# A change to a kernel

A Trainium2 kernel in raw Bass. Each change is traced through the code before it is run; then its result is given, and at the end why.

## The kernel

This version passes the check below. Parts that the changes do not touch are left out, as marked.

~~~python
from contextlib import ExitStack
import concourse.bass as bass
from concourse import mybir
F32, BF16, I32, I16 = mybir.dt.float32, mybir.dt.bfloat16, mybir.dt.int32, mybir.dt.int16
ALU, ACT, AX = mybir.AluOpType, mybir.ActivationFunctionType, mybir.AxisListType
P = 128
D = 256
KC = D // P
HEADS = 8
HD = D // HEADS
EPS = 1e-5
NEG = -1e30
FAR = 1_000_000.0
ACC = D + HEADS
KV = 2 * D
STATE = ACC + HEADS
SLOT = 4
R = 3
UN = 7
# ... lines 20 to 25 stand in the diff
LEVELS = COLS + P.bit_length() - 1
NODES = 8192
class Count:
    def __init__(self, sem, start=0):
        self.sem, self.base = sem, start
    def of(self, i, u, per=UN):
        return self.base + (i * per + (u + 1))
    def close(self, n):
        self.base += n
class Chain:
    def __init__(self, eng, sem):
        self.eng, self.sem, self.base = eng, sem, 0
    def inc(self, ins):
        ins.then_inc(self.sem, 1)
        self.base += 1
        return self.base
    def link(self, ins):
        self.eng.wait_ge(self.sem, self.inc(ins))
# ... lines 44 to 60 left out
def gnn_kernel(nc, x, src, dst, wp1, bp1, wm1, bm1, wm2, bm2, wm3, bm3, g2, b2, g3, b3,
               wq, bq, wk, bk, wv, bv, wo, bo, out):
    N, E = x.shape[0], src.shape[0]
    NT = -(-N // P)
    NT = -(-NT // UN) * UN
    TAIL = N - (NT - 1) * P
    NB = -(-(-(-E // P)) // J)
    NB = -(-NB // UB) * UB
    CH = NB * J
    LASTE = E - (P - 1) * CH
    EMPTY = P * CH
    PAD = NT * P - 1
    RP = -(-(-(-(E + (SLOT - 1) * N) // SLOT)) // P)
    NBA = -(-(-(-RP // R)) // UB) * UB
# ... lines 75 to 92 stand in the diff
        return bass.AP(tensor=v.tensor, offset=v.offset, ap=[[0, n], [1, v.shape[0]]])
    with ExitStack() as top:
# ... lines 95 to 97 left out
        def sb(stack, name, shape, dt=F32):
            names[name] = names.get(name, 0) + 1
            return stack.enter_context(nc.sbuf_tensor(f"{name}_{names[name]}", shape, dt))
        def sem(name):
            return top.enter_context(nc.semaphore(name))
        X = sb(top, "X", [P, NT, D])
        src_ix = sb(top, "src_ix", [P, CH + 2 * J], I32)
# ... lines 105 to 107 left out
        row_node = sb(top, "row_node", [P, RP + UB * R], I32)
        ident = sb(top, "ident", [P, P])
        node_ix = sb(top, "node_ix", [P, NT], I32)
        node_ix2 = sb(top, "node_ix2", [P, NT], I32)
        fix_ix = sb(top, "fix_ix", [P, C], I32)
# ... lines 113 to 119 stand in the diff
        sd = sb(top, "sd", [P, UN])
        rstd = sb(top, "rstd", [P, NT])
        nmr = sb(top, "nmr", [P, NT])
        rows_upto = sb(top, "rows_upto", [P, NT])
        rows_own = sb(top, "rows_own", [P, NT])
        trio = top.enter_context(nc.psum_tensor("trio", [P, 3 * 512], F32))
        wide = top.enter_context(nc.psum_tensor("wide", [P, 3 * 512], F32))
        tail = top.enter_context(nc.psum_tensor("tail", [P, 2 * 512], F32))
        bank = [t[:, n * 512:(n + 1) * 512] for t in (trio, wide) for n in range(3)] + [tail[:, n * 512:(n + 1) * 512] for n in range(2)]
        bank = bank[0:3] + [bank[6]] + bank[3:6] + [bank[7]]
        s_const = sem("s_const")
        const_base = [11]
        s_load = sem("s_load")
        s_misc = Count(sem("s_misc"))
        s_misc2 = Count(sem("s_misc2"))
        c_stat, c_sd, c_norm, c_h, c_T, c_hT, c_mm, c_y, c_z, c_out, c_ix = (
            Count(sem(n), UN) for n in ("c_stat", "c_sd", "c_norm", "c_h", "c_T", "c_hT", "c_mm", "c_y", "c_z",
                                    "c_out", "c_ix"))
        c_keep = Count(sem("c_keep"), UN)
        counts = (c_stat, c_sd, c_norm, c_h, c_T, c_hT, c_mm, c_y, c_z, c_out, c_ix, c_keep)
# ... lines 140 to 149 stand in the diff
        chain = Chain(nc.vector, sem("chain"))
        def block():
# ... lines 152 to 163 left out
        def ps_small(u):
# ... lines 165 to 167 left out
        ones = sb(top, "ones", [P, P])
        keys_of = {w: nc.dram_tensor(f"keys{w}", [P * w + 2], I32, kind="Internal").ap() for w in (CH, RP)}
# ... lines 170 to 252 left out
            def close(self):
                s_misc2.close(32)
        def norm_stages(v, a, of_y):
            def stats(i, u):
                at = chain.inc(v.bn_stats(stat[:, u, :], of_y(i, u)))
# ... lines 258 to 260 left out
            def recip(i, u):
                v.wait_ge(c_sd.sem, c_sd.of(i, u))
                tile = bass.ds(i * UN + u, 1)
                at = chain.inc(v.reciprocal(rstd[:, tile], sd[:, u:u + 1]))
                yield
                v.wait_ge(chain.sem, at)
                v.scalar_tensor_tensor(out=nmr[:, tile], in0=mv[:, u, 0:1], scalar=-1.0,
                                       in1=rstd[:, tile], op0=ALU.mult, op1=ALU.mult).then_inc(c_norm.sem, 1)
            def sqrt(i, u):
# ... lines 270 to 276 stand in the diff
                @blk.vector
                def _(v):
                    stats, recip, _ = norm_stages(v, None, lambda i, u: X[:, i * UN + u, :])
                    def finish(i, u):
                        if isinstance(i, int) and i * UN + u == 0:
                            v.wait_ge(s_misc2.sem, loaded)
                            if begin:
                                begin(v)
# ... lines 285 to 290 stand in the diff
                        def first(i, u):
                            v.wait_ge(s_misc2.sem, loaded)
# ... lines 293 to 310 left out
                def _(pe):
                    def turn(i, u):
# ... lines 313 to 317 left out
                    def multiply(i, u):
                        pe.wait_ge(c_hT.sem, c_hT.of(i, u))
                        pe.wait_ge(c_out.sem, c_out.of(i, prior(u, PRODUCT)))
# ... lines 321 to 324 left out
                    pe.wait_ge(s_misc2.sem, loaded)
# ... lines 326 to 331 stand in the diff
                        for dest, source in now:
# ... lines 333 to 336 left out
                        def store(i, u):
                            sp.wait_ge(c_out.sem, c_out.of(i, u))
                            store_sp(sp, i, u)
                        staged(sp, NT, UN, [(7, store)])
                        for u in range(UN):
                            sp.wait_ge(s_st[u].sem, s_st[u].base + (NT // UN) * 16 * stores)
# ... lines 343 to 345 left out
            for c in (c_stat, c_sd, c_norm, c_h, c_T, c_hT, c_mm, c_out):
                c.close(NT)
# ... lines 348 to 355 stand in the diff
                    if marks:
# ... lines 357 to 372 stand in the diff
                    done = [0] * J
                    def fold(k):
                        def stage(i, b):
                            n, (j, c) = i * UB + b, divmod(k, C)
                            if k == 0:
# ... lines 378 to 397 stand in the diff
                    for k in range(J):
                        stages += [(0, fold(k))] + fillers.get(k, []) + own.get(k, [])
                    staged(v, NB, UB, stages)
                @blk.sync
                def _(sp):
                    if marks:
                        marks.sync(sp)
                    side.sync(sp)
                    def store(i, b):
                        sp.wait_ge(c_batch.sem, c_batch.of(i, b, UB))
                        sp.dma_start(hist_p[:, bass.ds((i * UB + b) * J, J), :], G[b][:, :, :]).then_inc(s_hs[b].sem, 16)
                    staged(sp, NB, UB, tiles.sync(sp) + [(0, store)])
                    for b in range(UB):
                        sp.wait_ge(s_hs[b].sem, s_hs[b].base + (NB // UB) * 16)
                @blk.tensor
                def _(pe):
                    staged(pe, NB, UB, side.tensor(pe, *tiles.tensor(pe)))
                @blk.scalar
# ... lines 416 to 422 stand in the diff
                s_hs[b].close(NB // UB * 16)
# ... lines 424 to 427 left out
        class LayerInput:
            def __init__(self, st, w, bias, from_x, to_x=None):
                self.w, self.bias, self.from_x, self.to_x = w, bias, from_x, to_x
                self.h, self.hT = sb(st, "h", [P, UB, D]), sb(st, "hT", [P, D])
                self.turned, self.product = bank[7][:, 0:D], bank[7][:, D:2 * D]
            def vector(self, v):
                def keep(i, b):
                    v.wait_ge(c_mm.sem, c_mm.of(i, b, UB))
                    v.tensor_tensor(U[:, i * UB + b, :], self.product, self.bias[:, :], ALU.add).then_inc(c_keep.sem, 1)
# ... lines 437 to 469 left out
            def close(self):
                for c in (c_T, c_hT, c_mm, c_keep):
                    c.close(NT)
                if self.from_x:
                    c_h.close(NT)
                else:
                    for b in range(UB):
                        s_tile[b].close(len(range(b, NT, UB)) * 16)
        def is_first(i, b, k=0, first=1):
            return isinstance(i, int) and i * UB + b < first and k == 0
        def times(i, b, per, k=None):
            return i * (UB * per) + (b * per + (per if k is None else k))
        class Sort:
            def __init__(self, st):
                self.full = [sb(st, "full", [P, W]) for _ in range(2)]
# ... lines 485 to 487 left out
                self.perm = sb(st, "perm", [P, 2 * (LEVELS - COLS) - 1, P])
# ... lines 489 to 495 stand in the diff
                for k in range(1, LEVELS + 1):
# ... lines 497 to 690 left out
            def close(self):
                pass
        class Sorting:
            KEEP_AT = 4
            def __init__(self, sort):
                self.sort = sort
# ... lines 697 to 710 left out
            def close(self):
                pass
# ... lines 713 to 725 stand in the diff
                self.const0 = const_base[0]
                const_base[0] += 2
                self.need = 0
            def start_pool(self, g):
                g.iota(self.ti[:, :], [[1, SL]], base=0, channel_multiplier=0).then_inc(s_const, 1)
                g.iota(self.own_i[:, :], [[0, 1]], base=0, channel_multiplier=SL).then_inc(s_const, 1)
            def start(self, v):
                v.wait_ge(s_const, self.const0 + 2)
# ... lines 734 to 739 left out
            def pool(self, g):
                def stage(i, b):
                    n = i * UB + b
                    if n == self.LOOK:
                        g.wait_ge(self.sort.table, 16)
                        g.indirect_dma_start(self.first[:, :], None, before_row, bass.IndirectOffsetOnAxis(row_node[:, 0:1], 0)).then_inc(self.looked, 16)
                    if n == self.TAKE:
                        g.wait_ge(self.stored, 16)
                        g.wait_ge(self.found, 1)
                        g.indirect_dma_start(self.window[:, :], None, in_order, bass.IndirectOffsetOnAxis(self.at[:, 0:1], 0)).then_inc(self.taken, 16)
                return stage
            def vector(self, v):
                def find(i, b):
# ... lines 753 to 759 stand in the diff
                        if q < 0:
# ... lines 761 to 769 left out
            def aim(self, v, q):
                a, b, ti, window = (x[:, :] for x in (self.a, self.b, self.ti, self.window))
# ... lines 772 to 830 left out
            def close(self):
                pass
# ... lines 833 to 841 left out
        class RowNodes:
# ... lines 843 to 869 left out
            def tensor(self, pe):
                def count(i, u):
                    pe.wait_ge(self.made.sem, self.made.base + (i * (UN * 3) + (u + 1) * 3))
                    first = isinstance(i, int) and i * UN + u == 0
# ... lines 874 to 877 left out
            def finish(self, v):
                v.wait_ge(self.mm.sem, self.mm.base + NT)
                chain.link(v.tensor_scalar(row_node[:, 0:RP], self.total, float(PAD), None, ALU.min))
        def find_rows(degrees, sort):
# ... lines 882 to 911 stand in the diff
                    v.sem_inc(s_dve.sem, 1)
                    v.wait_ge(s_pe.sem, s_pe.base + 1)
                    for n, to in enumerate((by_dst, by_src)):
                        for half in range(2):
# ... lines 916 to 919 left out
                            else:
                                chain.inc(v.tensor_scalar(to[rows_of, :], bank[6][rows_of, cols], -1.0, None, ALU.mult))
                    v.wait_ge(chain.sem, chain.base)
# ... lines 923 to 928 stand in the diff
                        c, t = cum[k], tot[k]
# ... lines 930 to 948 left out
                        chain.link(v.tensor_scalar(c, c, float(none), float(none), ALU.add, ALU.min))
# ... lines 950 to 964 stand in the diff
            return v.tensor_tensor(made.rearrange("p (n c) -> p n c", c=chains), ident[:, :, None].to_broadcast([P, P, chains]),
                                   flags[:, None, :].to_broadcast([P, P, chains]), ALU.mult)
        def carry_max(G):
            last = G[UB - 1][:, J - C:J, :]
            ALL = P * C
            with ExitStack() as st, block() as blk:
# ... lines 971 to 973 left out
                found = G[1][:, 0:C, :]
# ... lines 975 to 979 left out
                def _(pe):
                    for k in range(KC):
                        for c in range(C):
                            pe.transpose(chains_of(bank[k][:, 0:ALL])[:, c, :], last[:, c, k * P:(k + 1) * P], ident[:, :])
                    pe.wait_ge(s_dve.sem, s_dve.base + 1)
                    pe.matmul(bank[7][:, 0:ALL], ones[:, :], made, start=True, stop=True).then_inc(s_pe.sem, 1)
                    pe.wait_ge(s_dve.sem, s_dve.base + 2)
                    for c in range(C):
                        for k in range(KC):
                            t = pe.transpose(carried[:, c, k * P:(k + 1) * P], chains_of(scanned[:, k, :])[:, c, :], ident[:, :])
                    t.then_inc(s_pe.sem, 1)
# ... lines 991 to 1007 left out
                def _(g):
                    g.wait_ge(s_dve.sem, s_dve.base + 1)
                    for c in range(C):
                        g.indirect_dma_start(found[:, c, :], None, hist, bass.IndirectOffsetOnAxis(fix_ix[:, c:c + 1], 0),
                                             bounds_check=EMPTY - 1, oob_is_err=False).then_inc(s_misc.sem, 16)
                    g.wait_ge(s_dve.sem, s_dve.base + 3)
                    for c in range(C):
                        g.indirect_dma_start(hist, bass.IndirectOffsetOnAxis(fix_ix[:, c:c + 1], 0), found[:, c, :], None,
                                             bounds_check=EMPTY - 1, oob_is_err=False).then_inc(s_misc.sem, 16)
                    g.wait_ge(s_misc.sem, m0 + 32 * C)
# ... lines 1018 to 1020 left out
        def node_gathers(blk, pool, table, width, last, nodes=None):
            @blk.gpsimd
            def _(g):
                if nodes:
                    nodes.pool(g)
                def gather(i, u):
                    g.wait_ge(c_ix.sem, c_ix.of(i, u))
                    g.wait_ge(c_T.sem, c_T.of(i - 1, u))
                    g.indirect_dma_start(pool[:, u, 0:width], None, table, bass.IndirectOffsetOnAxis(nix[:, u:u + 1], 0)).then_inc(s_gat[u].sem, 16)
                staged(g, NT, UN, [(0, gather)])
# ... lines 1031 to 1035 left out
        def combine(G, U, w, gain, bias, to_table, beside=None):
            residual = gain is not None
            with scope() as st, block() as blk:
# ... lines 1039 to 1120 left out
                if residual or to_table:
                    @blk.sync
                    def _(sp):
# ... lines 1124 to 1130 left out
                        if to_table:
                            for u in range(UN):
                                sp.wait_ge(s_st[u].sem, s_st[u].base + NT // UN * 16)
# ... lines 1134 to 1138 left out
            for u in range(UN):
                s_gat[u].close(NT // UN * 16)
                s_cur[u].close(NT // UN * 16 * residual)
# ... lines 1142 to 1155 stand in the diff
            HALF = SLOT * R // 2
            first = trio[:, 0:HALF * D].rearrange("p (k f) -> p k f", f=D)
# ... lines 1158 to 1164 stand in the diff
            with block() as blk:
                @blk.gpsimd
# ... lines 1167 to 1177 stand in the diff
                            at = (k % R * NBA + n) * SLOT + k // R
                            g.indirect_dma_start(kvs[b][:, k, :], None, kvtab, bass.IndirectOffsetOnAxis(dst_ix[:, at:at + 1], 0)).then_inc(s_eg[b].sem, 16)
                    staged(g, NBA, UB, [(0, gather)])
# ... lines 1181 to 1186 stand in the diff
                            v.wait_ge(chain.sem, at[of, n])
                    def keep(of, n, ins):
# ... lines 1189 to 1197 stand in the diff
                        def stage(i, b):
                            if half == 0:
                                v.wait_ge(c_e.sem, c_e.of(i, b, UB))
# ... lines 1201 to 1211 left out
                    def before(i, b):
                        n = i * UB + b
                        waits("top", n - 1)
                        keep("before", n, v.tensor_tensor(s[:, SLOT, :, :], state[(b - 1) % UB][:, :, ACC:STATE],
                                                          reset_of[:, :, n:n + 1].to_broadcast([P, R, HEADS]), ALU.add))
# ... lines 1217 to 1240 left out
                        keep("put_z", n, v.tensor_tensor(state[b][:, :, D:ACC], held[:, :, D:ACC], z_row[:, :, :], ALU.add))
                    def put_first(i, b):
# ... lines 1243 to 1245 left out
                    def top(i, b):
                        n = i * UB + b
                        waits("row_max", n)
                        v.wait_ge(s_hs[b].sem, s_hs[b].base + i * 16)
                        keep("top", n, v.tensor_tensor(state[b][:, :, ACC:STATE], row_max[:, :, :], s[:, SLOT, :, :], ALU.max))
                    def put_second(i, b):
                        waits("put", i * UB + b)
                        v.tensor_tensor(state[b][:, :, 0:D], held[:, :, 0:D], pairs[:, 1, :, :], ALU.add).then_inc(c_batch.sem, 1)
                    def differ(i, b):
                        waits("top", i * UB + b)
# ... lines 1256 to 1269 stand in the diff
                    staged(a, NBA, UB, [(0, bring), (1, expo)])
                @blk.sync
                def _(sp):
                    def store(i, b):
                        sp.wait_ge(c_batch.sem, c_batch.of(i, b, UB))
                        sp.dma_start(ahist_p[:, bass.ds((i * UB + b) * R, R), :], state[b][:, :, :]).then_inc(s_hs[b].sem, 16)
                    staged(sp, NBA, UB, [(0, store)])
                    for b in range(UB):
                        sp.wait_ge(s_hs[b].sem, s_hs[b].base + (NBA // UB) * 16)
# ... lines 1279 to 1295 left out
                found = sb(st, "found", [P, R, STATE])
                top_m = sb(st, "top_m", [P, R, HEADS])
                e2 = sb(st, "e2", [P, 2, R, HEADS])
                add = sb(st, "add", [P, R, ACC])
# ... lines 1300 to 1320 left out
                def _(a):
                    a.wait_ge(s_dve.sem, s_dve.base + 2)
                    a.activation(ar[:, :, :], ar[:, :, :], ACT.Exp).then_inc(c_e.sem, 1)
                    a.wait_ge(s_dve.sem, s_dve.base + 4)
                    a.activation(e2[:, :, :, :], e2[:, :, :, :], ACT.Exp).then_inc(c_e.sem, 1)
# ... lines 1326 to 1365 left out
                def _(g):
                    g.wait_ge(s_dve.sem, s_dve.base + 1)
                    for r in range(R):
                        g.indirect_dma_start(found[:, r, :], None, ahist, bass.IndirectOffsetOnAxis(row_fix_ix[:, r:r + 1], 0),
                                             bounds_check=NOROW - 1, oob_is_err=False).then_inc(s_misc.sem, 16)
                    g.wait_ge(s_dve.sem, s_dve.base + 5)
                    for r in range(R):
                        g.indirect_dma_start(ahist, bass.IndirectOffsetOnAxis(row_fix_ix[:, r:r + 1], 0), found[:, r, :], None,
                                             bounds_check=NOROW - 1, oob_is_err=False).then_inc(s_misc.sem, 16)
                    g.wait_ge(s_misc.sem, m0 + 32 * R)
# ... lines 1376 to 1403 left out
                def _(a):
                    def evac(i, u):
                        a.wait_ge(c_T.sem, c_T.of(i, u))
                        a.wait_ge(c_mm.sem, c_mm.of(i - 1, u))
                        a.activation(hT[:, u, :], ps_T(u), ACT.Copy).then_inc(c_hT.sem, 1)
                    staged(a, NT, UN, [(5, evac)])
# ... lines 1410 to 1425 left out
                def _(sp):
                    def store(i, u):
                        sp.wait_ge(c_out.sem, c_out.of(i, u))
                        sp.dma_start(out[bass.ds((i * UN + u) * P, P), :], o[:, u, :]).then_inc(s_st[u].sem, 16)
                    staged(sp, NT, UN, [(UN, store, NT - 1)])
                    sp.wait_ge(c_out.sem, c_out.of(NT // UN - 1, UN - 1))
                    sp.dma_start(out[(NT - 1) * P:N, :], o[0:TAIL, UN - 1, :]).then_inc(s_st[UN - 1].sem, 16)
                    for u in range(UN):
                        sp.wait_ge(s_st[u].sem, s_st[u].base + NT // UN * 16)
# ... lines 1435 to 1438 left out
                def _(sp):
                    sp.wait_ge(s_load, load_base[0])
        def chunks(w):
            return w.rearrange("(k p) n -> p k n", p=P)
        with scope() as l0:
# ... lines 1444 to 1468 left out
            with scope() as g:
                G = [sb(g, f"G{b}", [P, J, D]) for b in range(UB)]
                end_row, end_col = sb(g, "end_row", [P, NT]), sb(g, "end_col", [P, NT])
                sort = Sort(g)
# ... lines 1473 to 1479 left out
                with scope() as c:
                    max_pass(G, Sorting(sort), LayerInput(c, w_m2a, v_m2, False))
# ... lines 1482 to 1493 stand in the diff
            v_q, v_o, v_kv = sb(l1, "v_q", [P, D]), sb(l1, "v_o", [P, D]), sb(l1, "v_kv", [P, 2 * D])
            later = [(w_o[:, :, :], chunks(wo)), (v_o[:, :], rows(bo))]
            with scope() as t:
                as_given = sb(t, "as_given", [P, 2, KC, D])
                bias_given = sb(t, "bias_given", [P, 2, D])
                now = [(as_given[:, 0, :, :], chunks(wq)), (as_given[:, 1, :, :], chunks(wk)), (w_kv[:, :, D:2 * D], chunks(wv)),
                       (bias_given[:, 0, :], rows(bq)), (bias_given[:, 1, :], rows(bk)), (v_kv[:, D:2 * D], rows(bv))]
                okv, o = ring(t, "okv", KV), ring(t, "o")
                SC = float(HD) ** -0.5
# ... lines 1503 to 1508 stand in the diff
                                                     as_given[:, n, k, :].rearrange("p (d h) -> p h d", h=HEADS)))
# ... lines 1510 to 1512 left out
                def begin2(v):
                    chain.link(v.tensor_scalar(v_q[:, :], v_q[:, :], SC, None, ALU.mult))
                def emit2(v, i, u):
                    at = chain.inc(v.tensor_tensor(okv[:, u, 0:2 * D], ps_wide(u), v_kv[:, :], ALU.add))
                    yield
# ... lines 1518 to 1526 stand in the diff
                with scope() as q:
# ... lines 1528 to 1552 left out
~~~

## The check

Each version is built for the chip and then run in the instruction-level simulator with its race detector on. The run must end, and the outputs must be finite and agree with the reference within bounds. A version can fail by a data race, a semaphore race, a deadlock, NaN or inf, wrong values, a read of memory that it has not written, or a refusal by the build. The simulator fills memory that was never written with NaN and refuses most reads of bytes that still belong to an earlier tile.

## Change 1, to the kernel above

~~~diff
--- before.py
+++ after.py
@@ -20,6 +20,7 @@
 J = 9
 C = 3
 STEPS = J // C
+T = 3
 UB = 3
 W = 1024
 COLS = W.bit_length() - 1
@@ -75,18 +76,18 @@
     RP = NBA * R
     SL = RP * SLOT
     NOROW = P * RP
-    assert 0 < TAIL < P and 0 < LASTE < CH and PAD >= N
+    assert 0 < TAIL < P and 0 < LASTE < CH and PAD >= N and UB == T and NBA % T == 0 and NT * P >= N + T
     tab = nc.dram_tensor("tab", [NT * P, D], F32, kind="Internal").ap()
     hist = nc.dram_tensor("hist", [EMPTY + 1, D], F32, kind="Internal").ap()
     kvtab = nc.dram_tensor("kvtab", [NT * P, KV], F32, kind="Internal").ap()
     qtab = nc.dram_tensor("qtab", [NT * P, D], F32, kind="Internal").ap()
     ahist = nc.dram_tensor("ahist", [NOROW + 1, STATE], F32, kind="Internal").ap()
     in_order = nc.dram_tensor("in_order", [P * W, 1], I32, kind="Internal").ap()
-    before_row = nc.dram_tensor("before_row", [NT * P, 1], F32, kind="Internal").ap()
+    before_row = nc.dram_tensor("before_row", [NT * P, 2], F32, kind="Internal").ap()
     assert SLOT * RP * P + SL <= P * W and E <= P * W and NT * P <= NODES and N <= PAD < NODES
     tab_t = tab.rearrange("(t p) f -> t p f", p=P)
     kvtab_t = kvtab.rearrange("(t p) f -> t p f", p=P)
-    qtab_t = qtab.rearrange("(t p) f -> t p f", p=P)
+    qtab_flat = qtab.rearrange("n (f o) -> (n f) o", o=1)
     hist_p = hist[0:EMPTY, :].rearrange("(p j) f -> p j f", p=P)
     ahist_p = ahist[0:NOROW, :].rearrange("(p j) f -> p j f", p=P)
     def rows(v, n=P):
@@ -113,7 +114,10 @@
         row_fix_ix = sb(top, "row_fix_ix", [P, R], I32)
         flag = sb(top, "flag", [P, C])
         row_flag = sb(top, "row_flag", [P, R])
+        row_rank = row_node[:, 0:RP].bitcast(F32)
         eps = sb(top, "eps", [P, 1])
+        ix = sb(top, "ix", [P, UB, J], I32)
+        rank_ix = sb(top, "rank_ix", [P, NT], I32)
         nix = sb(top, "nix", [P, UN], I32)
         stat = sb(top, "stat", [P, UN, 6])
         mv = sb(top, "mv", [P, UN, 2])
@@ -140,10 +144,11 @@
         s_gat = [Count(sem(f"s_gat{u}")) for u in range(UN)]
         s_cur = [Count(sem(f"s_cur{u}")) for u in range(UN)]
         s_st = [Count(sem(f"s_st{u}")) for u in range(UN)]
+        s_put = [sem(f"s_put{u}") for u in range(UN)]
         s_tile = [Count(sem(f"s_tile{b}")) for b in range(UB)]
         s_eg = [Count(sem(f"s_eg{b}")) for b in range(UB)]
         s_hs = [Count(sem(f"s_hs{b}")) for b in range(UB)]
-        c_taken, c_batch, c_w, c_e = (Count(sem(n)) for n in ("c_taken", "c_batch", "c_w", "c_e"))
+        c_eix, c_taken, c_batch, c_w, c_e = (Count(sem(n)) for n in ("c_eix", "c_taken", "c_batch", "c_w", "c_e"))
         s_held = {"vector": sem("s_held_v"), "pool": sem("s_held_p")}
         s_pe = Count(sem("s_pe"))
         s_dve = Count(sem("s_dve"))
@@ -270,7 +275,7 @@
                 a.wait_ge(c_stat.sem, c_stat.of(i, u))
                 a.activation(sd[:, u:u + 1], mv[:, u, 1:2], ACT.Sqrt, bias=eps[:, 0:1]).then_inc(c_sd.sem, 1)
             return stats, recip, sqrt
-        def project(weights, emit, stores, store_sp, per_out, now, later, begin=None, shuffle=None):
+        def project(weights, emit, stores, store_sp, per_out, now, later, begin=None, shuffle=None, scatter=None):
             loaded = s_misc2.base + 16 * len(now)
             with scope() as st, block() as blk:
                 h, hT = ring(st, "h"), ring(st, "hT")
@@ -285,6 +290,8 @@
                         v.wait_ge(c_mm.sem, c_mm.of(i, u))
                         if stores:
                             v.wait_ge(s_st[u].sem, s_st[u].base + i * 16 * stores)
+                        if scatter:
+                            v.wait_ge(s_put[u], i * 16)
                         yield from emit(v, i, u)
                     stages = [(0, stats), (2, recip), (7, finish)]
                     if shuffle:
@@ -326,6 +333,15 @@
                     if shuffle:
                         pe.wait_ge(s_dve.sem, s_dve.base + 1)
                     staged(pe, NT, UN, [(4, turn), (6, multiply)])
+                if scatter:
+                    @blk.gpsimd
+                    def _(g):
+                        def by_rank(i, u):
+                            g.wait_ge(c_out.sem, c_out.of(i, u))
+                            scatter(g, i, u)
+                        staged(g, NT, UN, [(7, by_rank)])
+                        for u in range(UN):
+                            g.wait_ge(s_put[u], (NT // UN) * 16)
                 if stores:
                     @blk.sync
                     def _(sp):
@@ -348,8 +364,6 @@
             for c in s_st:
                 c.close((NT // UN) * 16 * stores)
         def max_pass(G, side, tiles, marks=None):
-            def edge(n, k):
-                return k % C * (CH // C) + n * STEPS + k // C
             with block() as blk:
                 @blk.gpsimd
                 def _(g):
@@ -357,16 +371,20 @@
                         marks.pool(g)
                     side.start_pool(g)
                     def gather(i, b):
-                        if i * UB + b >= 2:
-                            g.wait_ge(c_taken.sem, c_taken.of(i, b - 2, UB))
+                        g.wait_ge(c_eix.sem, c_eix.of(i, b, UB))
                         g.wait_ge(s_hs[b].sem, s_hs[b].base + i * 16)
                         for k in range(J):
-                            at = edge(i * UB + b, k)
-                            g.indirect_dma_start(G[b][:, k, :], None, tab, bass.IndirectOffsetOnAxis(src_ix[:, at:at + 1], 0)).then_inc(s_eg[b].sem, 16)
+                            g.indirect_dma_start(G[b][:, k, :], None, tab, bass.IndirectOffsetOnAxis(ix[:, b, k:k + 1], 0)).then_inc(s_eg[b].sem, 16)
                     staged(g, NB, UB, [(0, gather), (0, side.pool(g))])
                 @blk.vector
                 def _(v):
                     chain.link(v.memset(G[UB - 1][:, J - C:J, :], 0.0))
+                    def place(b, n):
+                        if n < NB:
+                            v.tensor_copy(ix[:, b, 0:J].rearrange("p (j c) -> p c j", c=C),
+                                          src_ix[:, 0:CH].rearrange("p (c s) -> p c s", c=C)[:, :, n * STEPS:(n + 1) * STEPS]).then_inc(c_eix.sem, 1)
+                    for m in range(2):
+                        place(m, m)
                     if marks:
                         marks.vector(v)
                     side.start(v)
@@ -378,20 +396,18 @@
                                 v.wait_ge(s_eg[b].sem, s_eg[b].base + (i * (16 * J) + 16 * J))
                             if k == C - 1 and n:
                                 v.wait_ge(c_batch.sem, c_batch.of(i, b - 1, UB))
-                            elif k == 2 * C - 1:
-                                v.wait_ge(c_taken.sem, c_taken.of(i, b, UB))
                             elif j or n:
                                 v.wait_ge(chain.sem, done[k - C if j else k - C + J])
                             before = G[b][:, k - C, :] if j else G[(b - 1) % UB][:, J - C + c, :]
-                            at = edge(n, k)
+                            at = c * (CH // C) + n * STEPS + j
                             ins = v.scalar_tensor_tensor(out=G[b][:, k, :], in0=before, scalar=reset[:, at:at + 1],
                                                          in1=G[b][:, k, :], op0=ALU.add, op1=ALU.max)
                             if k == J - 1:
                                 ins.then_inc(c_batch.sem, 1)
-                            elif k == C - 1:
-                                ins.then_inc(c_taken.sem, 1)
                             else:
                                 done[k] = chain.inc(ins)
+                            if k == 2 * C - 1:
+                                place((b + 2) % UB, n + 2)
                         return stage
                     fillers, own = side.vector(v), {side.KEEP_AT: tiles.vector(v)}
                     stages = []
@@ -416,7 +432,7 @@
                 def _(a):
                     fill, evac = tiles.scalar(a)
                     staged(a, NB, UB, fill + side.scalar(a, evac))
-            c_taken.close(NB)
+            c_eix.close(NB)
             c_batch.close(NB)
             for b in range(UB):
                 s_eg[b].close(NB // UB * 16 * J)
@@ -489,7 +505,7 @@
                 self.perms_all = 8 * (LEVELS - COLS) - 6
                 self.number, self.bits = sb(st, "number", [P, 1], I32), sb(st, "bits", [P, 8], I32)
                 self.sign, self.both = sb(st, "sign", [P, 8]), sb(st, "both", [P, 7])
-                self.before = sb(st, "before", [NT, P])
+                self.before = sb(st, "before", [NT, P, 2])
                 self.ready, self.swaps, self.perms, self.table = sem("sort_full"), sem("sort_swapped"), sem("sort_perms"), sem("sort_table")
                 self.need = 0
                 self.plan, t, q, made, swaps = [("signs",), ("key",)], 0, 0, 0, 0
@@ -713,13 +729,13 @@
         class Spread:
             KEEP_AT = 7
             LOOK, FIND, TAKE, BEGIN = 1, 4, 7, 14
-            def __init__(self, st, sort):
-                self.sort = sort
+            def __init__(self, st, sort, fresh):
+                self.sort, self.fresh = sort, fresh
                 self.window, self.ti = (sb(st, n, [P, SL], I32) for n in ("window", "ti"))
                 self.a, self.b = (sb(st, n, [P, SL]) for n in ("a", "b"))
                 self.c = sort.full[1][:, 0:SL]
                 self.moved = sb(st, "moved", [P, W // 2 + SL])
-                self.first = sb(st, "first", [P, 1])
+                self.first = sb(st, "first", [P, 2])
                 self.own_i, self.own, self.at = sb(st, "own_i", [P, 1], I32), sb(st, "own", [P, 1]), sb(st, "at", [P, 1], I32)
                 self.value, self.iota = trio[:, 0:SL], wide[:, 0:SL]
                 self.looked, self.found, self.stored, self.taken = (sem("spread_" + n) for n in ("looked", "found", "stored", "taken"))
@@ -753,7 +769,10 @@
                     if i * UB + b == self.FIND:
                         v.wait_ge(self.looked, 16)
                         v.wait_ge(chain.sem, self.need)
-                        v.tensor_tensor(self.at[:, :], self.first[:, :], self.own[:, :], ALU.add).then_inc(self.found, 1)
+                        v.tensor_tensor(self.at[:, :], self.first[:, 0:1], self.own[:, :], ALU.add).then_inc(self.found, 1)
+                        chain.link(v.tensor_tensor_scan(row_rank, ones[:, 0:1].to_broadcast([P, RP]), self.fresh, 0.0, ALU.mult, ALU.add))
+                        chain.link(v.tensor_tensor(self.first[:, 1:2], self.first[:, 1:2], row_rank[:, 0:1], ALU.subtract))
+                        chain.link(v.tensor_scalar(row_rank, row_rank, self.first[:, 1:2], float(NT * P - T), ALU.add, ALU.min))
                 def slot(at):
                     def stage(i, b):
                         q = 2 * (i * UB + b - self.BEGIN) + at
@@ -882,30 +901,34 @@
             HIGH, LOW = degrees.HIGH, degrees.LOW
             with ExitStack() as st, block() as blk:
                 space, parts, start = degrees.hot[:, :].bitcast(F32), [], 0
-                for size in [P, 2 * HIGH] + 14 * [NT]:
+                for size in [P, 2 * HIGH] + 18 * [NT] + [1]:
                     parts.append(space[:, start:start + size])
                     start += size
                 upto, sums, by_dst, by_src, has, ti, *sets = parts
-                ti, tot, cum, stepped = ti.bitcast(I32), sets[0:3], sets[3:6], sets[6:10]
+                ti, tot, cum, stepped, (full, rank, number, turn), total = ti.bitcast(I32), sets[0:3], sets[3:6], sets[6:10], sets[10:14], sets[14]
                 const0 = const_base[0]
-                const_base[0] += 1
+                const_base[0] += 2
                 @blk.gpsimd
                 def _(g):
                     g.affine_select(out=upto, in_=ones[:, :], compare_op=ALU.is_ge, fill=0.0, base=0,
                                     pattern=[[1, P]], channel_multiplier=-1).then_inc(s_const, 1)
+                    g.iota(number.bitcast(I32), [[P, NT]], base=0, channel_multiplier=1).then_inc(s_const, 1)
                 @blk.tensor
                 def _(pe):
                     pe.wait_ge(sort.perms, sort.perms_all)
                     pe.wait_ge(s_dve.sem, s_dve.base + 1)
                     pe.matmul(bank[6][:, 0:2 * HIGH], sort.perm[:, LOW.bit_length() - 1, :], sums, start=True, stop=True).then_inc(s_pe.sem, 1)
-                    pe.wait_ge(s_const, const0 + 1)
+                    pe.wait_ge(s_const, const0 + 2)
                     pe.wait_ge(s_dve.sem, s_dve.base + 2)
                     for k, own in enumerate((by_dst, rows_own[:, :], by_src)):
                         pe.matmul(bank[2 * k][:, 0:NT], upto, own, start=True, stop=True)
-                        m = pe.matmul(bank[2 * k + 1][:, 0:NT], ones[:, :], own, start=True, stop=True)
-                    m.then_inc(s_pe.sem, 1)
+                        pe.matmul(bank[2 * k + 1][:, 0:NT], ones[:, :], own, start=True, stop=True)
+                    pe.matmul(bank[6][:, 0:NT], upto, full, start=True, stop=True)
+                    pe.matmul(bank[7][:, 0:NT], ones[:, :], full, start=True, stop=True).then_inc(s_pe.sem, 1)
                     pe.wait_ge(s_dve.sem, s_dve.base + 3)
-                    pe.transpose(bank[7][0:NT, 0:P], cum[2], ident[:, :]).then_inc(s_pe.sem, 1)
+                    for k, of_node in enumerate((cum[2], rank)):
+                        t = pe.transpose(bank[7][0:NT, k * P:(k + 1) * P], of_node, ident[:, :])
+                    t.then_inc(s_pe.sem, 1)
                 @blk.vector
                 def _(v):
                     chain.link(v.tensor_copy(sums, degrees.sums))
@@ -923,6 +946,7 @@
                     chain.link(v.tensor_scalar(ti, by_src, SLOT - 1.0, None, ALU.add))
                     chain.link(v.tensor_scalar(ti, ti, SLOT.bit_length() - 1, None, ALU.logical_shift_right))
                     chain.link(v.tensor_copy(rows_own[:, :], ti))
+                    chain.link(v.tensor_scalar(full, rows_own[:, :], 0.0, None, ALU.is_gt))
                     v.sem_inc(s_dve.sem, 1)
                     v.wait_ge(s_pe.sem, s_pe.base + 2)
                     for k, (own, none, dest) in enumerate(((by_dst, EMPTY, node_ix), (rows_own[:, :], NOROW, node_ix2), (by_src, 0, None))):
@@ -950,15 +974,28 @@
                         chain.link(v.tensor_copy(dest[:, :], c))
                     chain.link(v.tensor_tensor(has, rows_own[:, :], rows_upto[:, :], ALU.subtract))
                     chain.link(v.scalar_tensor_tensor(out=cum[2], in0=has, scalar=float(SLOT), in1=cum[2], op0=ALU.mult, op1=ALU.add))
+                    v.wait_ge(s_const, const0 + 2)
+                    chain.inc(v.tensor_copy(has, number.bitcast(I32)))
+                    chain.link(v.tensor_copy(tot[0], bank[7][:, 0:NT]))
+                    chain.link(v.tensor_tensor_scan(turn, ones[:, 0:NT], tot[0], 0.0, ALU.mult, ALU.add))
+                    chain.inc(v.tensor_copy(total, turn[:, NT - 1:NT]))
+                    chain.link(v.tensor_tensor(rank, turn, tot[0], ALU.subtract))
+                    chain.link(v.tensor_tensor(rank, bank[6][:, 0:NT], rank, ALU.add))
+                    chain.link(v.tensor_tensor(rank, rank, full, ALU.subtract))
+                    chain.link(v.scalar_tensor_tensor(out=has, in0=has, scalar=total, in1=rank, op0=ALU.add, op1=ALU.subtract))
+                    chain.link(v.tensor_tensor(rank, rank, has, ALU.subtract))
+                    chain.link(v.tensor_tensor(rank, rank, full, ALU.mult))
+                    chain.link(v.tensor_tensor(rank, rank, has, ALU.add))
+                    chain.link(v.tensor_copy(rank_ix[:, :], rank))
                     v.sem_inc(s_dve.sem, 1)
                     divide(v, rows_upto[:, :], RP, end_row[:, :], end_col[:, :], ti, has)
                     v.wait_ge(s_pe.sem, s_pe.base + 3)
-                    chain.link(v.tensor_copy(sort.before[:, :], bank[7][0:NT, 0:P]))
+                    chain.link(v.tensor_copy(sort.before[:, :, :].rearrange("t p k -> t k p"), bank[7][0:NT, 0:2 * P].rearrange("t (k p) -> t k p", k=2)))
                     v.sem_inc(s_dve.sem, 1)
                 @blk.sync
                 def _(sp):
                     sp.wait_ge(s_dve.sem, s_dve.base + 4)
-                    sp.dma_start(before_row.rearrange("(t p) o -> t (p o)", p=P), sort.before[:, :]).then_inc(sort.table, 16)
+                    sp.dma_start(before_row.rearrange("(t p) o -> t (p o)", p=P), sort.before[:, :, :].rearrange("t p k -> t (p k)")).then_inc(sort.table, 16)
             s_dve.close(4)
             s_pe.close(3)
         def pass_flags(v, flags, made, chains):
@@ -1142,14 +1179,19 @@
                 s_st[u].close(NT // UN * 16 * to_table)
         def attention_pass(st, state, empty):
             kvs = [sb(st, f"kv{b}", [P, SLOT * R, KV]) for b in range(UB)]
-            qs = [sb(st, f"q{b}", [P, R, D]) for b in range(UB)]
+            qs = [sb(st, f"q{b}", [P, R, T, D]) for b in range(2)]
+            off = sb(st, "off", [P, RP // T, T])
             s = sb(st, "s", [P, SLOT + 1, R, HEADS])
             row_max = sb(st, "row_max", [P, R, HEADS])
             w = sb(st, "w", [P, UB, SLOT + 1, R, HEADS])
             z_row = sb(st, "z_row", [P, R, HEADS])
             pairs = sb(st, "pairs", [P, 2, R, D])
-            c_query, c_scored = sem("att_query"), sem("att_scored")
-            s_query = [sem(f"att_q{b}") for b in range(UB)]
+            c_query, c_scored, c_passed = sem("att_query"), sem("att_scored"), sem("att_passed")
+            s_query = [sem(f"att_q{b}") for b in range(2)]
+            WINDOWS = NBA // T
+            one_on = wide[:, R * D:R * D + R * WINDOWS * 2].rearrange("p (r w j) -> p r w j", r=R, j=2)
+            two_on = wide[:, R * D + R * WINDOWS * 2:R * D + R * WINDOWS * 3].rearrange("p (r w) -> p r w", r=R)
+            assert R * (D + WINDOWS * 3) <= 2 * 512
             query = wide[:, 0:R * D].rearrange("p (r f) -> p r f", f=D)
             wts = [bank[6][:, b * 128:b * 128 + (SLOT + 1) * R * HEADS].rearrange("p (e r h) -> p e r h", r=R, h=HEADS) for b in range(UB)]
             held = tail[:, 0:R * ACC].rearrange("p (r f) -> p r f", f=ACC)
@@ -1158,7 +1200,6 @@
             GATHERS = R * SLOT
             of_slot = dst_ix[:, 0:SL].rearrange("p (r n e) -> p r n e", r=R, e=SLOT)
             empty_of = empty[:, 0:SL].rearrange("p (r n e) -> p r n e", r=R, e=SLOT)
-            of_row = row_node[:, 0:RP].rearrange("p (r n) -> p r n", r=R)
             reset_of = row_reset[:, 0:RP].rearrange("p (r n) -> p r n", r=R)
             def heads(ap):
                 return ap.rearrange("p r (d h) -> p r d h", h=HEADS)
@@ -1167,11 +1208,13 @@
                 def _(g):
                     def gather(i, b):
                         n = i * UB + b
-                        if i:
-                            g.wait_ge(c_query, times(i - 1, b, 1))
-                        for r in range(R):
-                            at = r * NBA + n
-                            g.indirect_dma_start(qs[b][:, r, :], None, qtab, bass.IndirectOffsetOnAxis(row_node[:, at:at + 1], 0)).then_inc(s_query[b], 16)
+                        if b == 0:
+                            if i >= 2:
+                                g.wait_ge(c_passed, i - 1)
+                            for r in range(R):
+                                at = r * WINDOWS + i
+                                g.indirect_dma_start(qs[i % 2][:, r, :, :].rearrange("p t f -> p (t f)"), None, qtab_flat,
+                                                     bass.IndirectOffsetOnAxis(win_ix[:, at:at + 1], 0)).then_inc(s_query[i % 2], 16)
                         if i:
                             g.wait_ge(c_taken.sem, c_taken.of(i - 1, b, UB))
                         for k in range(R * SLOT):
@@ -1181,6 +1224,11 @@
                 @blk.vector
                 def _(v):
                     chain.link(v.memset(state[UB - 1][:, :, :], 0.0))
+                    ranks = row_rank.rearrange("p (w t) -> p w t", t=T)
+                    chain.link(v.tensor_tensor(off[:, :, :], ranks, ranks[:, :, 0:1].to_broadcast([P, RP // T, T]), ALU.subtract))
+                    offs = off[:, :, :].rearrange("p (r w) t -> p r w t", r=R)
+                    chain.inc(v.tensor_scalar(one_on, offs[:, :, :, 1:T], 1.0, None, ALU.is_ge))
+                    chain.link(v.tensor_scalar(two_on, offs[:, :, :, 2], 2.0, None, ALU.is_ge))
                     at = {}
                     def waits(of, n):
                         if n >= 0:
@@ -1189,9 +1237,24 @@
                         at[of, n] = chain.inc(ins)
                     def scores():
                         return s[:, 0:SLOT, :, :]
+                    def pass_on(i, b):
+                        if b == UB - 1:
+                            return
+                        q = qs[i % 2]
+                        v.wait_ge(c_query, times(i, b, 1) + 1)
+                        if b == 0:
+                            keep("query", i * UB + 1, v.copy_predicated(query, one_on[:, :, i, 0:1].bitcast(I32).to_broadcast([P, R, D]), q[:, :, 1, :]))
+                        else:
+                            chain.link(v.copy_predicated(query, one_on[:, :, i, 1:2].bitcast(I32).to_broadcast([P, R, D]), q[:, :, 1, :]))
+                            v.copy_predicated(query, two_on[:, :, i:i + 1].bitcast(I32).to_broadcast([P, R, D]), q[:, :, 2, :]).then_inc(c_passed, 1)
                     def multiply(i, b):
                         keys = kvs[b][:, :, 0:D].rearrange("p (e r) f -> p e r f", r=R)
-                        v.wait_ge(c_query, times(i, b, 1))
+                        if b == 0:
+                            v.wait_ge(c_query, times(i, b, 1))
+                        elif b == 1:
+                            waits("query", i * UB + b)
+                        else:
+                            v.wait_ge(c_passed, i + 1)
                         v.wait_ge(s_eg[b].sem, s_eg[b].base + (i * (16 * GATHERS) + 16 * GATHERS))
                         v.tensor_tensor(keys, keys, query[:, None, :, :].to_broadcast([P, SLOT, R, D]), ALU.mult).then_inc(c_scored, 1)
                     def weigh(half):
@@ -1256,14 +1319,15 @@
                         v.tensor_tensor(w[:, b, :, :, :], s[:, :, :, :], state[b][:, None, :, ACC:STATE].to_broadcast([P, SLOT + 1, R, HEADS]),
                                         ALU.subtract).then_inc(c_w.sem, 1)
                     staged(v, NBA, UB, [(0, multiply), (2, put_second), (1, weigh(0)), (0, add_up), (1, weigh(1)), (0, before), (0, block_empty), (1, hold),
-                                        (0, maximum), (1, pair), (0, top), (1, put_z), (0, differ), (1, put_first)])
+                                        (0, maximum), (0, pass_on), (1, pair), (0, top), (1, put_z), (0, differ), (1, put_first)])
                 @blk.scalar
                 def _(a):
                     def bring(i, b):
-                        a.wait_ge(s_query[b], i * (16 * R) + 16 * R)
+                        if b == 0:
+                            a.wait_ge(s_query[i % 2], (i // 2 + 1) * (16 * R))
                         if not is_first(i, b):
                             a.wait_ge(c_scored, times(i, b - 1, 1))
-                        a.activation(query, qs[b][:, :, :], ACT.Copy).then_inc(c_query, 1)
+                        a.activation(query, qs[i % 2][:, :, 0, :], ACT.Copy).then_inc(c_query, 1)
                     def expo(i, b):
                         a.wait_ge(c_w.sem, c_w.base + times(i, b, 1))
                         a.activation(wts[b], w[:, b, :, :, :], ACT.Exp).then_inc(c_e.sem, 1)
@@ -1482,12 +1546,12 @@
                 carry_max(G)
                 combine(G, U, w_m2b, v_g2, v_b2, True)
                 with scope() as c:
-                    spread = Spread(c, sort)
                     row_marks = Marks(c, row_node, RP, row_reset, row_fix_ix, row_flag, sort.perm[:, :, :].rearrange("p m f -> p (m f)"), R)
-                    max_pass(G, spread, LayerInput(c, w_m3a, v_m3, False, v_b3), row_marks)
+                    max_pass(G, Spread(c, sort, row_marks.neq[:, 0:RP]), LayerInput(c, w_m3a, v_m3, False, v_b3), row_marks)
                 carry_max(G)
                 combine(G, U, w_m3b, v_g3, None, False)
         empty = sb(top, "empty", [P, SL])
+        win_ix = sb(top, "win_ix", [P, RP // T], I32)
         with scope() as l1:
             w_q, w_o = sb(l1, "w_q", [P, KC, D]), sb(l1, "w_o", [P, KC, D])
             w_kv = sb(l1, "w_kv", [P, KC, 2 * D])
@@ -1503,6 +1567,7 @@
                 def by_head2(v):
                     chain.link(v.tensor_scalar(empty[:, :], dst_ix[:, 0:SL], 0.0, NEG, ALU.is_lt, ALU.mult))
                     chain.link(v.tensor_scalar(dst_ix[:, 0:SL], dst_ix[:, 0:SL], 0, None, ALU.max))
+                    chain.link(v.tensor_scalar(win_ix[:, :], row_rank.rearrange("p (w t) -> p w t", t=T)[:, :, 0], float(D), None, ALU.mult))
                     for n, w in enumerate((w_q[:, :, :], w_kv[:, :, 0:D])):
                         for k in range(KC):
                             chain.link(v.tensor_copy(w[:, k, :].rearrange("p (h d) -> p h d", h=HEADS),
@@ -1518,9 +1583,11 @@
                     v.wait_ge(chain.sem, at)
                     v.scalar_tensor_tensor(out=o[:, u, :], in0=ps_small(u), scalar=SC, in1=v_q[:, :], op0=ALU.mult, op1=ALU.add).then_inc(c_out.sem, 1)
                 def store2(sp, i, u):
-                    sp.dma_start(qtab_t[bass.ds(i * UN + u, 1), :, :].rearrange("a p f -> p (a f)"), o[:, u, :]).then_inc(s_st[u].sem, 16)
                     sp.dma_start(kvtab_t[bass.ds(i * UN + u, 1), :, :].rearrange("a p f -> p (a f)"), okv[:, u, :]).then_inc(s_st[u].sem, 16)
-                project([(lambda k: w_q[:, k, :], ps_small), (lambda k: w_kv[:, k, :], ps_wide)], emit2, 2, store2, 1, now, later, begin2, by_head2)
+                def scatter2(g, i, u):
+                    t = i * UN + u
+                    g.indirect_dma_start(qtab, bass.IndirectOffsetOnAxis(rank_ix[:, t:t + 1], 0), o[:, u, :], None).then_inc(s_put[u], 16)
+                project([(lambda k: w_q[:, k, :], ps_small), (lambda k: w_kv[:, k, :], ps_wide)], emit2, 1, store2, 1, now, later, begin2, by_head2, scatter2)
             all_loaded()
             with scope() as a:
                 state = [sb(a, f"state{b}", [P, R, STATE]) for b in range(UB)]
~~~

### Trace

1. Hunks in order.
- `T = 3`; asserts on `UB == T`, `NBA % T`, `NT * P >= N + T`; `before_row` gets 2 columns; `qtab_flat` is an element view of `qtab`.
- `row_rank` aliases `row_node[:, 0:RP]` as F32; new `ix`, `rank_ix`, `s_put`, `c_eix`.
- `project`: a Pool scatter with `s_put`.
- `max_pass`: indices pass through `ix`; `c_eix` replaces `c_taken`.
- `Sort.before` becomes [NT, P, 2]; `Spread` takes `fresh` and turns `row_node` into ranks.
- `find_rows`: `full`, `rank`, `number`, `turn`, `total`; banks 6 and 7; two transposes.
- `attention_pass`: windows of three query rows in `qs`, masks `one_on`/`two_on` in `wide`, `pass_on`, `c_passed`.
- Call sites: `Spread` after `Marks`, `win_ix`, `scatter2`, one store per tile.

2. Is the index copy right? `place(b, n)` puts `src_ix` column c*(CH/3)+n*3+j at `ix` column j*3+c. The old `edge(n, k)` with k=j*3+c gives the same number. `c_eix.of(i, b, UB)` is base+n+1. Places 0 and 1 come first, and fold n places n+2 while n+2 < NB. The total is NB, matching `c_eix.close(NB)`.

3. Is a slot of `ix` or `G` overwritten early? Fold 4 places batch 6 in slot 0, last read by gather 3. Fold 3 at k=0 waited for the full `s_eg[0]`, so gather 3 has landed. Gather 6 overwrites `G[0]`, whose tail columns fold 4 reads at k=0,1,2. Before the place, k=3,4,5 wait on `done[0]`, `done[1]`, `done[2]`; k=2 now increments the chain, so `done[2]` exists. k=8 uses `done[5]`, also set. The last trips place nothing. This closes.

4. Are the ranks right? `number` is 128t+p. `upto` gives inclusive counts in a tile, `turn - tot[0]` the earlier tiles, and subtracting `full` makes it exclusive. An empty node gets total+number-rank, so `rank_ix` is a permutation of NT*P slots. The scatter therefore repeats no row. Each arithmetic step is linked or covered by the next link's cumulative wait.

5. Banks 6 and 7 in `find_rows`: PE overwrites bank 6 after `s_dve` 2, when Vector has finished copying `by_dst` and `by_src` (`v.wait_ge(chain.sem, chain.base)`). Vector reads bank 7 through a link before `s_dve` 3, and only then do the transposes overwrite it. `s_pe` still gets three increments. `has` is reused by `divide` after its last rank use. Whether `degrees.hot` holds 4*NT+1 more words stands in left-out lines.

6. `before_row`: the copy lays k as the inner column, the DMA writes t by (p k), and the lookup takes two values per node into `first`. LOOK's DMA reads integer `row_node`; FIND waits `looked` for 16 before the scan overwrites the alias. `of_row` and the old query gather, the printed later readers as integers, are removed. What `Marks` keeps in `neq` is left out. If it flags a change from the previous row, the scan minus its first value plus the node's rank is right, and the clamp NT*P-3 keeps a window of three inside the table.

7. `project`: tile (i,u) waits `s_put[u]` at i*16 before rewriting `o`. The Pool scatter waits `c_out`, and the block ends on every `s_put` full count. `stores` is 1, matching the single remaining store. `win_ix` is written in `by_head2` before attention. Its largest value is below 8192*256 = 2097152, exact in fp32. The element-view gather follows the form of the `in_order` gather. This closes.

8. Query window counts: window 0 fills `qs[0]`, window 1 `qs[1]`, and window 2 waits `c_passed` 1. That increment follows the last masked copy of window 0, which waited for `c_query` 3, so the scalar read for b=2 is also done. `s_query[0]` reaches 48, then 96, and bring expects (i//2+1)*48. Window 2's increments cannot meet window 0's wait, since `c_passed` follows it.

9. Can `pass_on` deadlock? At n=0 it needs `c_query` 2, from bring 1, which waits `c_scored` 1, from multiply 0, earlier in the step. At n=4, bring 5 comes after expo 3, whose `c_w` came from differ 3 in the previous vector step. At the last window b=0 and b=1 have their successors and b=2 returns. No cycle.

10. Mask operands: `copy_predicated` takes its mask from PSUM and data from SBUF, writing PSUM. The Trainium skill's PSUM page allows one PSUM tensor input to a VectorE instruction, so this is legal. `one_on` j=0 serves row 1 and j=1 row 2; `two_on` then replaces row 2. 1.0 bitcast to I32 is nonzero.

11. Which bank holds the masks? `query` is `wide[:, 0:768]`: all of the first bank of `wide` and columns 0–255 of the second. `one_on` begins at column 768, and the assert ends both masks by 1024. Masks and the last third of `query` share the second bank, in all partitions. In steady state, is Vector's mask read kept from Scalar's query write? `pass_on` waits for the bring, and the next bring waits on `c_scored` of the multiply that follows `pass_on`. That closes for every later trip.

12. And the first trip? Vector writes the masks at block start: `chain.inc(v.tensor_scalar(one_on, ...))`, `chain.link(v.tensor_scalar(two_on, ...))`. Scalar's first instruction there is bring(0, 0): `if b == 0` it waits `s_query[0]` for 48, and `is_first` skips `c_scored`. The 48 comes from three Pool gathers, which at i=0 wait neither `c_passed` nor `c_taken`; `win_ix` dates from an earlier block. No semaphore leads from the mask writes to that activation. Bytes are disjoint, but PSUM's page says a ScalarE and a VectorE access to one bank and quadrant collide at different columns too, and must be guarded by bank.

13. Does timing save it? Vector has a memset of 816 elements, one subtraction and two compares; Scalar has three indirect gathers to wait for, so overlap may well not occur. That is latency, not an order. `multiply(0, 0)` itself waits for `bring(0, 0)`, so it does not order the mask writes before that bring.

14. Space: `qs` grows from 9216 to 18432 bytes, and `off`, `win_ix`, `ix`, `rank_ix` are small; N and E are not printed, so the total cannot be formed.

15. Weighing: indices, ranks, window recycling and waits close. The one open access pair is the mask write against the first bring in the second bank of `wide`, which no semaphore orders. If the detector judges banks by order, the forecast is a PSUM bank conflict at the start of attention; if only by overlap in time, the gathers' latency probably hides it. The forecast is the conflict, with real doubt.

Verdict before the run: it fails with a data race (chance of passing: 45 in 100).

### Result

The version failed with a data race.

~~~text
PsumBankConflict: PSUM bank conflict (core 0): Activation WRITE(wide) and the earlier DVE WRITE(wide) both use PSUM bank 4, partitions 0-31, and nothing orders them: the earlier instruction is DVE instruction #5456 and engine Activation is only synchronized with DVE instructions through #5452.
Prior Instruction I-31378 : DVE TensorScalarPtr out=[dt.float32@wide_set+924:[[1536, 128], [1, 78]]] in=[dt.float32@off_1_set+2:[[234, 128], [3, 78]], 2] op0=AluOpType.is_ge reverse0=False op1=AluOpType.bypass reverse1=False apply_transpose=False is_tensor_scalar_addr=False is_scalar_tensor_tensor=False is_tensor_tensor_scan=False negate_second_output=False  update:S[chain]++1
Current Instruction I-33877 : ACT Activation wait:S[att_q0]>=48 out=[dt.float32@wide_set:[[1536, 128], [1, 768]]] in=[dt.float32@q0_1_set:[[2304, 128], [768, 3], [1, 256]], 0, 1, 0] func=ActivationFunctionType.Copy  update:S[att_query]++1
~~~

## Trying a fix

Step 12 found this fault. The DVE write at `wide+924`, 78 long, is `two_on` (768 + 156, `WINDOWS` 26); the Activation write, 768 long, is `bring(0, 0)`, waiting only `att_q0` >= 48. Both use bank 4. The first bring needs a wait on both finished masks.

~~~diff
--- before.py
+++ after.py
@@ -1188,4 +1188,5 @@
             pairs = sb(st, "pairs", [P, 2, R, D])
             c_query, c_scored, c_passed = sem("att_query"), sem("att_scored"), sem("att_passed")
+            c_masked = sem("att_masked")
             s_query = [sem(f"att_q{b}") for b in range(2)]
             WINDOWS = NBA // T
@@ -1230,4 +1231,5 @@
                     chain.inc(v.tensor_scalar(one_on, offs[:, :, :, 1:T], 1.0, None, ALU.is_ge))
                     chain.link(v.tensor_scalar(two_on, offs[:, :, :, 2], 2.0, None, ALU.is_ge))
+                    v.sem_inc(c_masked, 1)
                     at = {}
                     def waits(of, n):
@@ -1332,4 +1334,5 @@
                         a.wait_ge(c_w.sem, c_w.base + times(i, b, 1))
                         a.activation(wts[b], w[:, b, :, :, :], ACT.Exp).then_inc(c_e.sem, 1)
+                    a.wait_ge(c_masked, 1)
                     staged(a, NBA, UB, [(0, bring), (1, expo)])
                 @blk.sync
~~~

The link on `two_on` waits for the cumulative chain count, so `c_masked` rises only after both mask writes. Scalar waits for it before any bring, and Vector reaches it without waiting on Scalar, so no cycle arises. Later trips are ordered by `c_query` and `c_scored`. The cost is one more semaphore; the remaining risk is a fault in the rest of attention, which the stopped run had not reached. Chance of passing: 83 in 100.

The patched version passed the check.

The pass confirms that `c_masked` orders both mask writes before the first bring, and that the check meets no second fault behind it; the patched version was not run on a chip. The patch cures the fault and keeps the windows, masks and ranks.

## Why change 1 failed

The deciding rule, in the message and the Trainium skill's PSUM page, is that two engines on one bank and quadrant need an order even at different columns. Before the change, the printed Vector code of the block put no constants in the spare columns beside `query` and read `query` only after `c_query`.

On a chip, an overlap would raise the collision error and could drop the colliding writes. Whether the gathers' latency always prevents it is not settled; not run.

The trace in hindsight. The forecast was right. Step 12 decided it, after step 11 placed masks and `query` in one bank. Recounted: 3 gathers of 16 make 48; the memset covers 3*272 = 816 elements; `qs` goes from 9216 to 18432 bytes; query columns 512 to 767 fall in the mask bank. The result settles step 15's doubt: the checker judges by order, not by overlap in time. Step 13's latency argument did not count. The other counts, in steps 2, 3, 8 and 9, are consistent with the patched version passing. Steps 5 and 6 left `degrees.hot` and `neq` to unprinted lines; the patched version keeps both.

To carry over. When a change puts new data in spare columns of a PSUM bank that another engine reads or writes, check that something orders each pair of accesses by the two engines to a shared quadrant of it, in either direction and from the first trip on; waits that order the steady state may not cover the first trip.
